# A change to a kernel

A Trainium2 kernel in raw Bass. Each change is traced through the code before it is run; then its result is given, and at the end why.

## The inputs

From the reference program:

~~~python
kernel_name = 'mk_early_fusion_d1_tok_img4096_r4_9c5c8c'
~~~

The reference program's inputs, by name, type and shape:

~~~text
x: float32 [16, 128, 64, 2]
txt: float32 [16, 77, 1024]
L0_tok_log_dt: float32 [128]
L0_tok_B: float32 [128, 64, 2]
L0_tok_inv_A_real: float32 [128, 64]
L0_tok_A_imag: float32 [128, 64]
L0_attn_Wqkv: float32 [1024, 1088]
L0_attn_Wo: float32 [1024, 1024]
L0_ffn_base_W: float32 [1024, 1024]
L0_ffn_base_b: float32 [1024]
L0_ffn_router_W: float32 [15, 1024]
L0_ffn_router_b: float32 [15]
L0_ffn_A: float32 [8, 16, 1024]
L0_ffn_B: float32 [8, 1024, 16]
L0_ffn_expert_map: int32 [15]
~~~

## The kernel

This version passes the check below. Parts that the changes do not touch are left out, as marked.

~~~python
import math
from contextlib import ExitStack
import numpy as np
import concourse.bass as bass
from concourse import mybir
F32, F32R, I32 = mybir.dt.float32, mybir.dt.float32r, mybir.dt.int32
ALU, ACT, AX = mybir.AluOpType, mybir.ActivationFunctionType, mybir.AxisListType
SEQS, CH, STATES = 16, 128, 64
TXT, DM = 77, 1024
S = CH + TXT
TOK = SEQS * S
HEADS, HD = 32, 32
KC = DM // 128
# ... lines 14 to 16 left out
AH = DM // 128
ROUND = 1.5 * 2.0 ** 23
TWO_PI = 6.28318
HCH = 16
MIX_STEPS = CH // HCH
QRING = 3
PAIRS = SEQS // 2
PT = 2 * S
# ... lines 25 to 28 left out
TILES = [(0, 0, CH), (0, CH, TXT), (1, 0, CH), (1, CH, TXT)]
# ... lines 30 to 41 left out
def wait_apart(eng, sem, count, met, met_count=1):
# ... lines 43 to 49 left out
    def __init__(self, eng, sem, base=0, met=None):
        self.eng, self.sem, self.base, self.n, self.met = eng, sem, base, 0, met
# ... lines 52 to 54 left out
    def wait(self, apart=False):
# ... lines 56 to 67 left out
def rsqrt_step(nc, k, y, v, t):
    if k == 0:
        return nc.vector.tensor_scalar(y.bitcast(I32), v.bitcast(I32), -0.5, RSQRT_GUESS, ALU.mult, ALU.add)
# ... lines 71 to 74 left out
    return nc.vector.scalar_tensor_tensor(out=y, in0=t, scalar=1.5, in1=y, op0=ALU.add, op1=ALU.mult)
# ... lines 76 to 78 left out
def exp_exact(nc, link, y, x, n, r):
    v = nc.vector
    link(v.tensor_scalar(n, x, 1.0 / math.log(2.0), ROUND, ALU.mult, ALU.add))
    link(v.tensor_scalar(n, n, ROUND, None, ALU.subtract))
    link(v.scalar_tensor_tensor(out=r, in0=n, scalar=-0.693359375, in1=x, op0=ALU.mult, op1=ALU.add))
    link(v.scalar_tensor_tensor(out=r, in0=n, scalar=0.693359375 - math.log(2.0), in1=r, op0=ALU.mult, op1=ALU.add))
    link(v.tensor_scalar(y, r, 1.0 / 5040, None, ALU.mult))
    for k in (6, 5, 4, 3, 2, 1):
        link(v.scalar_tensor_tensor(out=y, in0=y, scalar=1.0 / math.factorial(k), in1=r, op0=ALU.add, op1=ALU.mult))
    link(v.tensor_scalar(n.bitcast(I32), n, 2.0 ** 23, 127 * 2.0 ** 23, ALU.mult, ALU.add))
    link(v.scalar_tensor_tensor(out=y, in0=y, scalar=1.0, in1=n, op0=ALU.add, op1=ALU.mult))
def mixer_block(nc, ctx, io, W):
    def sb(name, shape, dt=F32):
        return ctx.enter_context(nc.sbuf_tensor(name, shape, dt))
    def sem(name):
# ... lines 94 to 108 stand in the diff
        else:
            home = W["ht"][:, 2 * half + step % 2, :]
        return home.rearrange("p (h b) -> p h b", h=HCH // 2)
    BANKS_STEP = HCH // 4
    HALF = HCH // 2
    ps = [ctx.enter_context(nc.psum_tensor(f"mix_ps{i}", [128, 4, 128], F32)) for i in range(BANKS_STEP)]
    arg = [ctx.enter_context(nc.psum_tensor(f"mix_arg{i}", [128, HALF, 128], F32)) for i in range(2)]
    par_loaded, steps_loaded, x_loaded = sem("par_loaded"), sem("steps_loaded"), sem("x_loaded")
    ident_loaded, txt_copied = sem("ident_loaded"), sem("txt_copied")
    w_loaded, wqkv_copied = [sem(f"w_loaded{i}") for i in range(3)], sem("wqkv_copied")
# ... lines 119 to 124 stand in the diff
    frac_ready, wave_ready = sem("frac_ready"), sem("wave_ready")
    q_ready, x2_ready, x_ready = sem("q_ready"), sem("x2_ready"), sem("x_ready")
    mix_done, y_copied = sem("mix_done"), sem("y_copied")
    y_stored, w2_copied = [sem("y_stored0"), sem("y_stored1")], sem("w2_copied")
    LDT_IAR, BRE, BIM, AIM = par[:, 0:2], par[:, 2], par[:, 3], par[:, 4]
    DT, ARE, RE, TURNS, DRE, DIM_ = (small[:, i] for i in range(6))
    early = X2[:, 1].rearrange("p h a c -> p (h a c)")[:, 0:10 * CH].rearrange("p (i h) -> p i h", h=CH)
    TH, F_D, SIN1, SIN2, T0, T1, T2, T3, INV, T4 = (early[:, i] for i in range(10))
    DT_ARE, PAIR0, PAIR1 = small[:, 0:2], early[:, 4:6], early[:, 6:8]
    G1, G2 = tab[:, 0], tab[:, 3]
    ROWS = 64
    splits = [X[:, 1].rearrange("p h a c -> p (h a c)")[:, i * MIX_STEPS * ROWS:(i + 1) * MIX_STEPS * ROWS]
              .rearrange("p (s r) -> p s r", r=ROWS) for i in range(2)]
    PIECES = KC + 1
    h_rows = io["h_dram"].rearrange("(c s) (a b) -> a c s b", s=S, b=128)
# ... lines 140 to 146 stand in the diff
    scratch = tab[:, 1].rearrange("p h a -> p (h a)")
    st = scratch[:, 0:24].rearrange("p (c a b) -> p c a b", c=2, a=2)
    mvt = scratch[:, 24:28].rearrange("p (c a) -> p c a", c=2)
    rs, rt, ve = (scratch[:, 28 + 2 * i:30 + 2 * i] for i in range(3))
    txt_done = sem("txt_done")
    with nc.Block() as block:
        @block.sync
# ... lines 154 to 161 stand in the diff
            for dst, name in ((xre, "x_re"), (xim, "x_im")):
                for half in halves:
                    sp.dma_start(dst[half], io[name]).then_inc(x_loaded, 16)
            sp.dma_start(io["wqkv_dram"], io["Wqkv"]).then_inc(wqkv_copied, 16)
            sp.dma_start(io["h_dram"].rearrange("(c s) d -> c s d", s=S)[:, CH:S, :], io["txt"]).then_inc(txt_copied, 16)
            for step in range(MIX_STEPS):
                if step == 0:
                    sp.wait_ge(wqkv_copied, 16)
                    for n in range(PIECES // 3):
                        cols = slice(3 * n * DM, (3 * n + 3) * DM)
                        sp.dma_start(W["wq_lo"][:, cols].bitcast(F32), io["wqkv_dram"][:, cols]).then_inc(w_loaded[n], 16)
                if step == 1:
                    for dst, name in (("base_dram", "base_WT"), ("arw_dram", "ARW")):
                        sp.dma_start(io[dst], io[name]).then_inc(w2_copied, 16)
                if step == FINE - 1:
                    sp.wait_ge(q_ready, 2 * FINE)
                    for c in range(2):
                        sp.dma_start(W["ht"][0:TXT, 2 * c + 1, :], io["txt"][c]).then_inc(W["h_loaded"][2 * c + 1], 16)
                sp.wait_ge(y_copied, BANKS_STEP * (step + 1))
                for a in range(AH if step < LAST else SP_LAST):
                    sp.dma_start(h_rows[a][:, step * HCH:(step + 1) * HCH, :], Y[a * SEQS:(a + 1) * SEQS, step % 2]).then_inc(y_stored[step % 2], 16)
            for q in y_stored:
                sp.wait_ge(q, STORED_STEP * MIX_STEPS // 2)
            for c in range(2):
                sp.dma_start(W["ht"][0:CH, 2 * c, :], io["h_dram"][c * S:c * S + CH, :]).then_inc(W["h_loaded"][2 * c], 16)
            sp.wait_ge(txt_copied, 16)
            sp.wait_ge(w2_copied, 32)
        @block.scalar
        def _(act):
            def half_of(x, half):
                return x[:, HALF * half:HALF * half + HALF, :]
            def round_turns(step, half):
# ... lines 194 to 200 stand in the diff
                nc.scalar.activation(q, q, ACT.Sin, scale=-TWO_PI).then_inc(wave_ready, 1)
            def magnitudes(step):
                for half in range(2):
                    act.wait_ge(re_done, 2 * step + half + 1)
                    if step == LAST:
                        act.wait_ge(x_ready, MIX_STEPS // 2)
                        act.wait_ge(x2_ready, MIX_STEPS // 2)
# ... lines 208 to 233 stand in the diff
            def hi_piece(k):
                act.wait_ge(w_loaded[k // 3], 16)
                nc.scalar.activation(piece(W["wq_hi"], k), piece(W["wq_lo"], k).bitcast(F32), ACT.Copy).then_inc(w_hi, 1)
            def copy_out(step, q):
                if q == 0 and step == 1:
                    act.wait_ge(tab_ready, 2)
                elif q == 0 and step >= 2:
                    act.wait_ge(y_stored[step % 2], STORED_STEP * (step // 2))
                act.wait_ge(mix_done, step * BANKS_STEP + q + 1)
                nc.scalar.activation(Y[:, step % 2, 4 * q:4 * q + 4, :], ps[q][:], ACT.Copy).then_inc(y_copied, 1)
# ... lines 244 to 251 left out
            for step in range(MIX_STEPS):
                more = step + 2 < MIX_STEPS
# ... lines 254 to 266 left out
            act.wait_ge(y_copied, BANKS_STEP * MIX_STEPS)
            for a in range(SP_LAST, AH):
                act.dma_start(h_rows[a][:, LAST * HCH:CH, :], Y[a * SEQS:(a + 1) * SEQS, LAST % 2]).then_inc(y_stored[LAST % 2], 16)
        @block.vector
        def _(dve):
            one = Chain(dve, chain)
            link, free = one.done, one.issued
            v = nc.vector
            free(v.memset(X[:, 1].rearrange("p h a c -> p (h a c)")[:, 0:2 * MIX_STEPS * ROWS], 0.0))
            dve.wait_ge(par_loaded, 16)
            exp_exact(nc, link, DT_ARE, LDT_IAR, PAIR0, PAIR1)
            link(v.tensor_scalar(ARE, ARE, -1.0, None, ALU.mult))
            v.tensor_tensor(RE, ARE, DT, ALU.mult).then_inc(re_ready, 1)
# ... lines 280 to 300 stand in the diff
            def fraction(step):
                for half in range(2):
                    hs = slice(HALF * half, HALF * half + HALF)
                    dve.wait_ge(rounded, 2 * step + half + 1)
                    q = Q[:, step % QRING, hs]
                    v.scalar_tensor_tensor(out=q, in0=q, scalar=ROUND, in1=arg[half][:], op0=ALU.subtract, op1=ALU.subtract).then_inc(frac_ready, 1)
            def inputs(step):
                hs = slice(step * HCH, (step + 1) * HCH)
                if step == 0:
                    one.wait()
                    dve.wait_ge(x_loaded, 16 * X_LOADS)
                if step == 1:
                    dve.wait_ge(split_turned, 2)
                if step >= 2:
                    dve.wait_ge(mix_done, (step - 1) * BANKS_STEP)
                dve.wait_ge(tab_ready, 1 if step < MIX_STEPS // 2 else 2)
                v.tensor_tensor(X[:, step % 2], xre[:, hs].unsqueeze(2).to_broadcast((128, HCH, AH, SEQS)),
                                G1[:, hs].unsqueeze(3).to_broadcast((128, HCH, AH, SEQS)), ALU.mult).then_inc(x_ready, 1)
                v.tensor_tensor(X2[:, step % 2], xim[:, hs].unsqueeze(2).to_broadcast((128, HCH, AH, SEQS)),
                                G2[:, hs].unsqueeze(3).to_broadcast((128, HCH, AH, SEQS)), ALU.mult).then_inc(x2_ready, 1)
            def waves(step):
                dve.wait_ge(wave_ready, step + 1)
                for half in range(2):
# ... lines 324 to 330 stand in the diff
            link(v.reciprocal(INV, T2))
            link(v.tensor_scalar(INV, INV, 2.0, None, ALU.mult))
# ... lines 333 to 341 stand in the diff
            link(v.tensor_tensor(T1, T1, SIN2, ALU.mult))
            free(v.tensor_tensor(T2, T0, ARE, ALU.mult))
            free(v.tensor_tensor(T3, T1, AIM, ALU.mult))
            free(v.tensor_tensor(TH, T1, ARE, ALU.mult))
            link(v.tensor_tensor(T4, T0, AIM, ALU.mult))
            free(v.tensor_tensor(T2, T2, T3, ALU.add))
            link(v.tensor_tensor(TH, TH, T4, ALU.subtract))
            free(v.tensor_tensor(T2, T2, INV, ALU.mult))
            link(v.tensor_tensor(T3, TH, INV, ALU.mult))
            free(v.tensor_tensor(T0, BRE, T2, ALU.mult))
            free(v.tensor_tensor(T1, BIM, T3, ALU.mult))
            free(v.tensor_tensor(TH, BRE, T3, ALU.mult))
            link(v.tensor_tensor(T4, BIM, T2, ALU.mult))
            free(v.tensor_tensor(DRE, T0, T1, ALU.subtract))
            link(v.tensor_tensor(DIM_, TH, T4, ALU.add))
            def tables(part, link, free):
                hs = slice(part * CH // 2, (part + 1) * CH // 2)
                t1, t2, t3 = tab[:, 1, hs], tab[:, 2, hs], tab[:, 3, hs]
                ta, tc, td, te = (Y[:, 1].rearrange("p h b -> p (h b)")[:, i * 512:(i + 1) * 512].rearrange("p (h a) -> p h a", a=AH) for i in range(4))
                dre, dim = (z[:, hs].unsqueeze(2).to_broadcast((128, CH // 2, AH)) for z in (DRE, DIM_))
                free(v.tensor_tensor(t1, t1, t3, ALU.mult))
                link(v.tensor_tensor(t2, t2, t3, ALU.mult))
                free(v.tensor_tensor(ta, dre, t1, ALU.mult))
                free(v.tensor_tensor(tc, dim, t2, ALU.mult))
                free(v.tensor_tensor(td, dre, t2, ALU.mult))
# ... lines 367 to 373 stand in the diff
            waves(0)
            tables(1, link, free)
            one.wait()
            for step in range(LAST):
                inputs(step + 1)
                if step + 2 < MIX_STEPS:
                    fraction(step + 2)
                waves(step + 1)
            for c in range(2):
                dve.wait_ge(W["h_loaded"][2 * c + 1], 16)
                x = W["ht"][0:TXT, 2 * c + 1, :]
                free(v.bn_stats(st[0:TXT, c, 0, :], x[:, 0:512]))
                link(v.bn_stats(st[0:TXT, c, 1, :], x[:, 512:1024]))
                link(v.bn_aggr(mvt[0:TXT, c, :], st[0:TXT, c].rearrange("p a b -> p (a b)")))
            link(v.tensor_scalar(ve[0:TXT], mvt[0:TXT, :, 1], EPS, None, ALU.add))
            for k in range(RSQRT_LINKS):
                link(rsqrt_step(nc, k, rs[0:TXT], ve[0:TXT], rt[0:TXT]))
            for c in range(2):
                x = W["ht"][0:TXT, 2 * c + 1, :]
                v.tensor_scalar(x, x, mvt[0:TXT, c, 0:1], rs[0:TXT, c:c + 1], ALU.subtract, ALU.mult).then_inc(txt_done, 1)
# ... lines 394 to 397 left out
        def _(pe):
            def powers(step, half, kind, done):
                rows = slice(step % 2 * ROWS, step % 2 * ROWS + ROWS)
                for i in range(2):
                    last = nc.tensor.matmul(arg[half][:, 4 * i:4 * i + 4, :], args_w[rows, kind, step // 2, :],
                                            steps_r[half][rows, i * 512:(i + 1) * 512], start=True, stop=True)
# ... lines 404 to 411 left out
            def mix(step, q):
                pe.wait_ge(q_ready, 2 * step + q // 2 + 1)
                if step >= 1:
                    pe.wait_ge(y_copied, BANKS_STEP * (step - 1) + q + 1)
                for j in range(4 * q, 4 * q + 4):
                    for x, first in ((X, True), (X2, False)):
                        last = nc.tensor.matmul(ps[q][:, j % 4, :], x[:, step % 2, j].rearrange("p a c -> p (a c)"),
                                                Q[:, step % QRING, j, :], start=first, stop=not first)
                last.then_inc(mix_done, 1)
            pe.wait_ge(ident_loaded, 16)
            for i in range(2):
                pe.wait_ge(split_ready, i + 1)
# ... lines 424 to 439 stand in the diff
                mix(step, 0)
                if step + 2 < MIX_STEPS:
                    for half in range(2):
                        turns(step + 2, half)
                for q in (1, 2):
                    mix(step, q)
                if step + 2 < MIX_STEPS:
                    for half in range(2):
                        decay(step + 2, half)
                mix(step, 3)
def attention_block(nc, ctx, io, W):
    def sb(name, shape, dt=F32):
        return ctx.enter_context(nc.sbuf_tensor(name, shape, dt))
    def pb(name, shape):
        return ctx.enter_context(nc.psum_tensor(name, shape, F32))
    def sem(name):
        return ctx.enter_context(nc.semaphore(name))
    ident = W["ident"]
    wq = [W["wq_hi"][:, 0:KC * DM].rearrange("p (k m) -> p k m", k=KC), W["wq_lo"][:, 0:KC * DM].rearrange("p (k m) -> p k m", k=KC)]
    wkv = [w[:, KC * DM:(KC + 1) * DM].rearrange("p (k m) -> p k m", k=KC) for w in (W["wq_hi"], W["wq_lo"])]
    ht = W["ht"]
    stats, mv = sb("stats", [128, 4, 2, 6]), sb("mv", [128, 4, 2])
    rstd, rtmp, veps = sb("rstd", [128, 4]), sb("rtmp", [128, 4]), sb("veps", [128, 4])
    xT = [sb("xT_hi", [128, KC, PT], F32R), sb("xT_lo", [128, KC, PT], F32R)]
    q_hi, q_lo = sb("q_hi", [128, 2, PT], F32R), sb("q_lo", [128, 2, PT], F32R)
    QR = 3 * HD + 4
    Qs = sb("Qs", [128, 2, GH, PT], F32R)
    Ks = sb("Ks", [128, 2, 2, S + 1], F32R)
    crow = sb("crow", [128, 16 + 4 * (S + 1)])
    vT = sb("vT", [128, PT])
    V0, V1 = sb("V0", [128, 2, HD]), sb("V1", [128, 2, HD])
    mask = sb("mask", [128, 2 * 128])
    P = sb("P", [128, 2, GH, CH + S])
    nmax, den, rden = (sb(n, [128, 2, 2, 2, 4]) for n in ("nmax", "den", "rden"))
    PTR = sb("PTR", [128, 2, GH, S + TXT])
    PT0, PT1 = PTR[:, :, :, 0:S], PTR[:, :, :, S:S + TXT]
    att = sb("att", [128, 2, 2, S])
# ... lines 477 to 509 left out
        at = (slot - LN_SLOT) % SLOTS * GH + i - after
        return LN_AT.index(at) if at in LN_AT else None
# ... lines 512 to 517 left out
    def last_in(banks, bank):
        return max(i for i in range(KC) if banks[i] == bank)
# ... lines 520 to 529 left out
    def wo_piece(last, slot, i, after=0):
        turn = GH * slot + i - after + (GH * SLOTS if last is None else 0)
        return SPLIT_AT.index(turn) if last in (True, None) and turn in SPLIT_AT else None
# ... lines 533 to 536 left out
    def out_half(slot, i, after=0):
        at = GH * slot + i - OUT_FROM - after
        return (at // KC, at % KC) if 0 <= at < HALVES * KC else (None, None)
    def part_of(w, n):
        if MAIN[n] == "kv":
            return w[:, KC * DM:(KC + 1) * DM].rearrange("p (k m) -> p k m", k=KC)
        j = MAIN[n][1]
        return w[:, 0:KC * DM].rearrange("p (k m) -> p k m", k=KC)[:, :, 128 * j:128 * j + 128]
    def wo_stage(n):
        return ht[:, n % WO_RING, :].rearrange("p (k m) -> p k m", k=KC)
    def half_of(x, half):
        return x[:, half * KC // 2:(half + 1) * KC // 2, :]
# ... lines 549 to 565 left out
    with nc.Block() as block:
        @block.sync
        def _(sp):
            def load_h(p, s):
                c, t0, n = TILES[s]
                r0 = p * PT + (c * S + t0)
                sp.dma_start(ht[0:n, s, :], io["h_dram"][bass.ds(r0, n), :]).then_inc(h_loaded[s], 16)
# ... lines 573 to 579 left out
            def store_att(p, j):
                g, b = j // 2, j % 2
                sp.wait_ge(att_copied, 8 * p + j + 1)
                dst = io["att_dram"].rearrange("(k p) t -> p k t", p=128)[:, 2 * g:2 * g + 2, bass.ds(p * PT + b * S, S)]
                sp.dma_start(dst, att[:, b, :, :]).then_inc(att_stored[b], 16)
# ... lines 585 to 595 left out
            def load_res(t):
                sp.dma_start(ht[:, RES_SLOT[t], :], io["h_dram"][t * 128:(t + 1) * 128, :]).then_inc(res_loaded[t], 16)
            def store_res(t):
                sp.wait_ge(half_read, 2 * t + 2)
                sp.dma_start(io["h_dram"][t * 128:(t + 1) * 128, :], ht[:, RES_SLOT[t], :]).then_inc(res_stored, 16)
# ... lines 601 to 641 left out
            sp.dma_start(crow[96:100, :], io["rows"]).then_inc(const_loaded, 16)
# ... lines 643 to 650 left out
        def _(pe):
            def scores(p, j, i):
# ... lines 653 to 662 left out
                bank, q = sc[i % 2], Qs[0:QR, g % 2, i, b * S:(b + 1) * S]
                nc.tensor.matmul(bank[:, 0:CH], q[:, 0:CH], Ks[0:QR, g // 2, b, 0:CH], start=True, stop=True)
                nc.tensor.matmul(bank[0:TXT, CH:CH + S + 1], q[:, CH:S], Ks[0:QR, g // 2, b, :],
                                 start=True, stop=True).then_inc(scores_done, 1)
            def turn(p, j, i):
# ... lines 668 to 670 left out
                bank, src = pt[i % 2], P[:, j % 2, i, :]
                nc.tensor.transpose(bank[:, 0:CH], src[:, 0:CH], ident[:])
                nc.tensor.transpose(bank[:, CH:S], src[0:TXT, CH:2 * CH], ident[0:TXT, 0:TXT])
                nc.tensor.transpose(bank[0:TXT, S:S + TXT], src[0:TXT, 2 * CH:CH + S],
                                    ident[0:TXT, 0:TXT]).then_inc(transposed, 1)
            def values(p, j):
# ... lines 677 to 681 left out
                for q in range(4):
                    rows = slice(32 * q, 32 * q + 32)
                    nc.tensor.matmul(o[rows, 0:2 * S], V0[:, b, :], PT0[:, j % 2, q:q + 5:4, :], start=True, stop=False)
                for q in range(4):
                    rows = slice(32 * q, 32 * q + 32)
                    last = nc.tensor.matmul(o[rows, 0:2 * S].rearrange("p (c t) -> p c t", c=2)[:, :, CH:S],
                                            V1[0:TXT, b, :], PT1[0:TXT, j % 2, q:q + 5:4, :], start=False, stop=True)
                last.then_inc(av_done, 1)
            def three(out, w, cols, i):
                for m, (a, x) in enumerate(((0, 0), (0, 1), (1, 0))):
# ... lines 692 to 773 left out
        def _(act):
            def exp_head(p, j, i):
                act.wait_ge(scores_biased, 64 * p + 8 * j + i + 1)
                for t, (rows, cols) in enumerate(((slice(0, CH), slice(0, CH)), (slice(0, TXT), slice(CH, CH + S)))):
                    at = (rows, j % 2, i // 4, t, slice(i % 4, i % 4 + 1))
                    last = nc.scalar.activation(P[rows, j % 2, i, cols], P[rows, j % 2, i, cols], ACT.Exp, scale=-1.0,
                                                bias=nmax[at], accum_out=den[at])
                last.then_inc(exp_done, 1)
            def a_hi(t):
# ... lines 783 to 785 left out
                nc.scalar.activation(aT[t % 2][0], W["at"][:, t % 2], ACT.Copy).then_inc(ta_hi, 1)
            def hi_ln(p, i):
                act.wait_ge(ln_turned, KC * p + i + 1)
                nc.scalar.activation(xT[0][:, i, :], pr[banks_of(p)[i]][:, 0:PT], ACT.Copy).then_inc(ln_hi, 1)
            def hi_part(p, slot):
                what, src = MAIN[slot], pr[MAIN_BANK[slot]]
                act.wait_ge(main_done, SLOTS * p + slot + 1)
                if what == "kv":
# ... lines 794 to 798 left out
                    nc.scalar.activation(vT[96:128, :], src[96:128, 0:PT], ACT.Copy).then_inc(main_hi, 1)
                else:
                    k = what[1]
                    wait_count(act, q_stacked[k % 2], 16 * STACKS * (4 * p + k // 2))
                    nc.scalar.activation(q_hi[:, k % 2, :], src[:, 0:PT], ACT.Copy, scale=-SCALE).then_inc(main_hi, 1)
            def body(p, first, last):
                for slot, main, sj, tj, aj in slots(p, first, last):
                    for i in range(GH):
# ... lines 807 to 816 left out
                        if k is not None:
                            act.wait_ge(wo_loaded[k // 2], 16)
                            nc.scalar.activation(half_of(part_of(W["wq_hi"], k // 2), k % 2), half_of(wo_stage(k // 2), k % 2),
                                                 ACT.Copy).then_inc(wo_hi, 1)
                        if last is None and GH * slot + i in A_HI_AT:
                            a_hi(A_HI_AT.index(GH * slot + i))
                        if i == 6 and aj is not None:
# ... lines 824 to 826 left out
                            nc.scalar.activation(att[:, j % 2].rearrange("p c t -> p (c t)"), av[:, 0:2 * S], ACT.Copy).then_inc(att_copied, 1)
# ... lines 828 to 834 left out
        def _(pool):
            def apply_ln(p, s):
# ... lines 837 to 840 left out
                nc.gpsimd.tensor_scalar(ht[0:n, s, :], ht[0:n, s, :], mv[0:n, s, 0:1], rstd[0:n, s:s + 1],
                                        ALU.subtract, ALU.mult).then_inc(xn_ready, 1)
# ... lines 843 to 861 left out
            nc.gpsimd.tensor_copy(Qs[96:100].rearrange("p s h t -> p (s h) t"),
                                  crow[96:100, 0:16].unsqueeze(2).to_broadcast((4, 16, PT))).then_inc(rows_ready, 1)
# ... lines 864 to 868 left out
        def _(dve):
# ... lines 870 to 884 left out
            def a_lo(t, half):
                dve.wait_ge(ta_hi, t + 1)
                v.tensor_tensor(half_of(aT[t % 2][1], half), half_of(W["at"][:, t % 2], half), half_of(aT[t % 2][0], half).bitcast(F32),
                                ALU.subtract).then_inc(ta_lo, 1)
            def add_half(half):
# ... lines 890 to 892 left out
                v.tensor_tensor(ht[:, RES_SLOT[t], cols], pr[half % BANKS][:, 0:512], ht[:, RES_SLOT[t], cols], ALU.add).then_inc(half_read, 1)
            def lo_ln(p, i):
                dve.wait_ge(ln_hi, KC * p + i + 1)
                v.tensor_tensor(xT[1][:, i, :], pr[banks_of(p)[i]][:, 0:PT], xT[0][:, i, :].bitcast(F32), ALU.subtract).then_inc(ln_read, 1)
            def lo_part(p, slot):
                what, src = MAIN[slot], pr[MAIN_BANK[slot]]
                dve.wait_ge(main_hi, SLOTS * p + slot + 1)
                if what == "kv":
                    rows = src[HD:2 * HD, 0:PT].rearrange("p (b t) -> p b t", b=2)
# ... lines 902 to 905 left out
                else:
                    k = what[1]
                    v.scalar_tensor_tensor(out=q_lo[:, k % 2, :], in0=src[:, 0:PT], scalar=-SCALE,
                                           in1=q_hi[:, k % 2, :].bitcast(F32), op0=ALU.mult, op1=ALU.subtract).then_inc(main_read, 1)
# ... lines 910 to 931 left out
            def ln_apply(p, s, link, tiles=1):
# ... lines 933 to 935 left out
                v.tensor_scalar(ht[0:n, s, :], ht[0:n, s, :], mv[0:n, s, 0:1], rstd[0:n, s:s + 1],
                                ALU.subtract, ALU.mult).then_inc(xn_ready, tiles)
            def body(p, first, last):
                link = Chain(dve, chain, CHAINS * (p + 1) - TEXT_CHAINS if last is False else 0, const_ready)
                for slot, main, sj, tj, aj in slots(p, first, last):
                    for i in range(GH):
# ... lines 942 to 953 left out
                        if k is not None:
                            dve.wait_ge(wo_hi, k + 1)
                            hi, lo = (half_of(part_of(W[w], k // 2), k % 2) for w in ("wq_hi", "wq_lo"))
                            v.tensor_tensor(lo, half_of(wo_stage(k // 2), k % 2), hi.bitcast(F32), ALU.subtract).then_inc(wo_lo, 1)
# ... lines 958 to 993 left out
def mlp_block(nc, ctx, io, W):
    def sb(name, shape, dt=F32):
        return ctx.enter_context(nc.sbuf_tensor(name, shape, dt))
    def pb(name):
        return ctx.enter_context(nc.psum_tensor(name, [128, 512], F32))
    def sem(name):
        return ctx.enter_context(nc.semaphore(name))
# ... lines 1001 to 1009 left out
        half = (k - KC) * KC // 2
# ... lines 1011 to 1019 left out
    base_b, rout_b = W["ht"][:, 3, :], sb("rout_b", [128, ROUTES])
    emap, emapf, sel_map = sb("emap", [128, ROUTES], I32), sb("emapf", [128, ROUTES]), sb("sel_map", [128, EXPERTS, ROUTES])
    at, a_loaded = W["at"], W["a_loaded"]
# ... lines 1023 to 1057 left out
    def rows(u, par):
# ... lines 1059 to 1063 left out
    with nc.Block() as block:
        @block.sync
        def _(sp):
# ... lines 1067 to 1069 left out
            def load_res(t, par, n):
                sp.dma_start(rows(t, par)[0:n, :], io["h_dram"][bass.ds(row0(t), n), :]).then_inc(r_loaded[par], 16)
# ... lines 1072 to 1080 left out
            def body(t, par, half_t, n, n1, n2):
# ... lines 1082 to 1090 left out
                sp.dma_start(io["out"][bass.ds(row0(t), n), :], rows(t, par)[0:n, :]).then_inc(out_stored[par], 16)
# ... lines 1092 to 1098 left out
        def _(pe):
            def three(bank, n, lhs, w, cols, K, start=True, stop=True, between=None, between_at=KC // 2, reopen=False):
                for k in range(K):
                    if k == between_at and between is not None:
                        between()
                    for m, (a, b) in enumerate(((0, 0), (0, 1), (1, 0))):
                        last = nc.tensor.matmul(bank[0:n, 0:cols.stop - cols.start], lhs[a][:, k, 0:n], w[b][:, k, cols],
# ... lines 1106 to 1111 left out
            def attn_out(t, par, n, between=None):
# ... lines 1113 to 1119 left out
                three(wo_ps[0], n, a, wo, slice(0, 512), KC, between=(lambda: pe.wait_ge(a_lo, 1)) if first else None)
                if between is not None:
                    between()
                three(wo_ps[1], n, a, wo, slice(512, 1024), KC).then_inc(wo_done, 1)
# ... lines 1124 to 1130 left out
            def body(t, par, half_t, n, n1, n2):
# ... lines 1132 to 1136 left out
                three(base_ps[0], n, xT, w2, slice(*CHUNKS[0]), KC, between=lambda: pe.wait_ge(xT_lo, 2 * t + 2)).then_inc(ar_done, 1)
# ... lines 1138 to 1146 left out
                three(base_ps[1], n, xT, w2, slice(*CHUNKS[1]), KC, stop=False)
                three(base_ps[2], n, xT, w2, slice(*CHUNKS[2]), KC, stop=False, between_at=TURN_AT, between=turns)
# ... lines 1149 to 1151 left out
                zz = [q[:, 0:n].unsqueeze(1) for q in zT]
                for i, (bank, (at_col, cols)) in enumerate(zip(base_ps, OUT_AT)):
                    three(bank[:, at_col:at_col + cols.stop - cols.start], n, zz, wB, cols, 1, start=False, reopen=(i == 0)).then_inc(base_done, 1)
# ... lines 1155 to 1160 left out
        def _(act):
            def x_hi(t, n):
                for half in range(2):
                    act.wait_ge(xT_done, 2 * t + half + 1)
                    src = x_ps[half][:, :].rearrange("p (q t) -> p q t", q=4)[:, :, 0:n]
                    nc.scalar.activation(xT[0][:, 4 * half:4 * half + 4, 0:n], src, ACT.Copy).then_inc(xT_hi, 1)
            def a_first(half, done):
                k = slice(half * KC // 2, (half + 1) * KC // 2)
                nc.scalar.activation(aT[0][:, 0, k, :], at[:, 0, k, :], ACT.Copy).then_inc(done, 1)
            def a_split(half_t, t, par, n):
                act.wait_ge(a_loaded[par], 16 * half_t + 16)
                wait_count(act, wo_done, t - 1)
                nc.scalar.activation(aT[0][:, par, :, 0:n], at[:, par, :, 0:n], ACT.Copy).then_inc(a_hi, 1)
            def body(t, par, half_t, n, n1, n2):
                act.wait_ge(logits_ready, t + 1)
                nc.scalar.activation(ex[0:n], lg[0:n], ACT.Exp, bias=nm[0:n, 0:1], accum_out=dn[0:n, 0:1]).then_inc(exp_ready, 1)
                act.wait_ge(zT_done, t + 1)
                nc.scalar.activation(zT[0][:, 0:n], z_ps[:, 0:n], ACT.Copy).then_inc(zT_hi, 1)
# ... lines 1179 to 1186 left out
            for k in range(PIECES):
                act.wait_ge(w_loaded[k], 16)
                nc.scalar.activation(w2_part(w_hi, k), raw(k), ACT.Copy).then_inc(hi_split, 1)
# ... lines 1190 to 1192 left out
        def _(pool):
            def add_bias(t, par, n):
                pool.wait_ge(x_ready, t + 1)
                nc.gpsimd.tensor_tensor(rows(t, par)[0:n, :], rows(t, par)[0:n, :], base_b[0:n, :], ALU.add).then_inc(biased, 1)
# ... lines 1197 to 1204 left out
        def _(dve):
            v = nc.vector
            def residual_ln(t, par, half_t, n, link):
                dve.wait_ge(r_loaded[par], 16 * half_t + 16)
                if attends(t):
                    dve.wait_ge(wo_done, t + 1)
                    link.done(v.tensor_tensor(h2[0:n, par, 0:512], wo_ps[0][0:n, :], h2[0:n, par, 0:512], ALU.add))
                    v.tensor_tensor(h2[0:n, par, 512:1024], wo_ps[1][0:n, :], h2[0:n, par, 512:1024], ALU.add).then_inc(wo_read, 1)
                    dve.wait_ge(wo_read, t + 1)
                x = rows(t, par)
# ... lines 1215 to 1217 left out
                link.done(v.tensor_scalar(veps[0:n], mv[0:n, 1:2], EPS, None, ALU.add))
                rsqrt_newton(nc, link.done, rstd[0:n], veps[0:n], rtmp[0:n])
                wait_count(dve, xT_done, 2 * t)
                v.tensor_scalar(xn[0:n, :], x[0:n, :], mv[0:n, 0:1], rstd[0:n, 0:1], ALU.subtract, ALU.mult).then_inc(x_ready, 1)
            def lo_first(half, ready, done):
                k = slice(half * KC // 2, (half + 1) * KC // 2)
                dve.wait_ge(ready, 1)
                v.tensor_tensor(aT[1][:, 0, k, :], at[:, 0, k, :], aT[0][:, 0, k, :].bitcast(F32), ALU.subtract).then_inc(done, 1)
            def att_lo(t, par, n):
                dve.wait_ge(a_hi, t + 1)
                v.tensor_tensor(aT[1][:, par, :, 0:n], at[:, par, :, 0:n], aT[0][:, par, :, 0:n].bitcast(F32), ALU.subtract).then_inc(a_lo, 1)
            def x_lo(t, n, half):
                dve.wait_ge(xT_hi, 2 * t + half + 1)
                src = x_ps[half][:, :].rearrange("p (q t) -> p q t", q=4)[:, :, 0:n]
                c = slice(4 * half, 4 * half + 4)
                v.tensor_tensor(xT[1][:, c, 0:n], src, xT[0][:, c, 0:n].bitcast(F32), ALU.subtract).then_inc(xT_lo, 1)
            def add_base(t, par, n, i):
                at_col, cols = OUT_AT[i]
                dve.wait_ge(base_done, 3 * t + i + 1)
                x = rows(t, par)[0:n, cols]
                return v.tensor_tensor(x, base_ps[i][0:n, at_col:at_col + cols.stop - cols.start], x, ALU.add)
            def router(t, n, link):
                dve.wait_ge(ar_done, t + 1)
                link.done(v.tensor_tensor(lg[0:n], ar_ps[0:n, ER:ER + ROUTES], rout_b[0:n], ALU.add), apart=True)
# ... lines 1242 to 1246 left out
                link.done(v.tensor_tensor(er[0:n], ex[0:n], er[0:n], ALU.subtract))
                link.done(v.tensor_tensor(wsel[0:n], er[0:n].unsqueeze(1).to_broadcast((n, EXPERTS, ROUTES)), sel_map[0:n], ALU.mult))
                link.done(v.tensor_reduce(w8[0:n], wsel[0:n], AX.X, ALU.add))
# ... lines 1250 to 1252 left out
                v.scalar_tensor_tensor(out=z[0:n].rearrange("p (e r) -> p e r", e=EXPERTS),
                                       in0=ar_ps[0:n, 0:ER].rearrange("p (e r) -> p e r", e=EXPERTS), scalar=rd[0:n, 0:1],
                                       in1=w8[0:n].unsqueeze(2).to_broadcast((n, EXPERTS, RANK)), op0=ALU.mult, op1=ALU.mult).then_inc(z_ready, 1)
            def body(t, par, half_t, n, n1, n2):
# ... lines 1257 to 1263 left out
                v.tensor_tensor(zT[1][:, 0:n], z_ps[:, 0:n], zT[0][:, 0:n].bitcast(F32), ALU.subtract).then_inc(zT_lo, 1)
# ... lines 1265 to 1280 left out
            for k in range(PIECES):
                dve.wait_ge(hi_split, k + 1)
                v.tensor_tensor(w2_part(w_lo, k), raw(k), w2_part(w_hi, k).bitcast(F32), ALU.subtract).then_inc(lo_split, 1)
# ... lines 1284 to 1293 left out
def build(nc, io):
    with ExitStack() as whole:
        W = {"ident": whole.enter_context(nc.sbuf_tensor("ident", [128, 128], F32))}
        W["ht"] = whole.enter_context(nc.sbuf_tensor("ht", [128, 4, DM], F32))
        W["h_loaded"] = [whole.enter_context(nc.semaphore(f"h_loaded{i}")) for i in range(4)]
        for n in ("wq_hi", "wq_lo"):
            W[n] = whole.enter_context(nc.sbuf_tensor(n, [128, (KC + 1) * DM], F32R))
        with ExitStack() as ctx:
            mixer_block(nc, ctx, io, W)
        W["at"] = whole.enter_context(nc.sbuf_tensor("at", [128, 2, KC, 128], F32))
        W["a_loaded"] = [whole.enter_context(nc.semaphore(f"a_loaded{i}")) for i in range(2)]
# ... lines 1305 to 1308 left out
def constants():
    f = np.float32
    base = 2.0 ** (-2.0 ** (-(math.log2(HEADS) - 3)))
    slopes = (base ** np.arange(1, HEADS + 1, dtype=np.float64)).astype(f)
    hi = (((slopes.view(np.uint32) + np.uint32(0x800)) & np.uint32(0xFFFFF000))).view(f)
    lo = slopes - hi
    rows = np.zeros((4, 16 + 4 * (S + 1)), f)
    for slot in range(2):
        for late in range(2):
            g = slot + 2 * late
            rows[2 * late, slot * GH:(slot + 1) * GH] = hi[g * GH:(g + 1) * GH]
            rows[2 * late + 1, slot * GH:(slot + 1) * GH] = lo[g * GH:(g + 1) * GH]
    pos = np.zeros((2, 2, S + 1), f)
    pos[:, :, :S] = -np.arange(S, dtype=f)
    zero = np.zeros_like(pos[0])
    for late in range(2):
# ... lines 1325 to 1342 stand in the diff
        "rows": rows,
    }
def kernel(**inputs):
    import concourse.bacc as bacc
    from concourse.bass_utils import run_bass_kernel_spmd
    g = {k: np.asarray(v) for k, v in inputs.items()}
    x, wqkv = g["x"], g["L0_attn_Wqkv"]
    arw = np.zeros((DM, 144), np.float32)
    arw[:, 0:ER] = g["L0_ffn_A"].reshape(ER, DM).T
    arw[:, ER:ER + ROUTES] = g["L0_ffn_router_W"].T
    laid = {
# ... lines 1354 to 1356 left out
        "par": np.concatenate([np.stack([np.broadcast_to(g["L0_tok_log_dt"], (64, CH)), g["L0_tok_inv_A_real"].T,
                                         g["L0_tok_B"][..., 0].T, g["L0_tok_B"][..., 1].T, g["L0_tok_A_imag"].T], 1)] * 2, 0),
        "Wqkv": np.concatenate([wqkv[:, 0:DM].reshape(KC, 128, KC, 4, HD).transpose(1, 0, 2, 4, 3).reshape(128, KC * DM),
                                wqkv[:, [*[DM + i % HD for i in range(3 * HD)], *range(DM + HD, DM + 2 * HD)]]
                                .reshape(KC, 128, 128).transpose(1, 0, 2).reshape(128, DM)], 1),
        "Wo": g["L0_attn_Wo"].reshape(KC, 128, KC, 128).transpose(2, 1, 0, 3),
# ... lines 1363 to 1365 left out
        "ARW": arw.reshape(KC, 128, 144).transpose(1, 0, 2),
        "BT": g["L0_ffn_B"].transpose(0, 2, 1).reshape(ER, DM),
# ... lines 1368 to 1371 left out
    arrays, io = {}, {}
    for name, a in laid.items():
        a = np.ascontiguousarray(a)
        arrays[f"in_{name}"] = a
        io[name] = nc.dram_tensor(f"in_{name}", a.shape, mybir.dt.from_np(a.dtype), kind="ExternalInput").ap()
    io["h_dram"] = nc.dram_tensor("h_dram", (TOK, DM), F32, kind="Internal").ap()
    io["att_dram"] = nc.dram_tensor("att_dram", (DM, TOK), F32, kind="Internal").ap()
    io["wqkv_dram"] = nc.dram_tensor("wqkv_dram", (128, (KC + 1) * DM), F32, kind="Internal").ap()
    io["base_dram"] = nc.dram_tensor("base_dram", (DM, DM), F32, kind="Internal").ap()
    io["arw_dram"] = nc.dram_tensor("arw_dram", (128, KC, ARW), F32, kind="Internal").ap()
    io["out"] = nc.dram_tensor("out_0", (TOK, DM), F32, kind="ExternalOutput").ap()
    build(nc, io)
    r = run_bass_kernel_spmd(nc, [arrays], core_ids=[0])
    return r.results[0]["out_0"].reshape(SEQS, S, DM)
~~~

## The check

Each version is built for the chip and then run in the instruction-level simulator with its race detector on. The run must end, and the outputs must be finite and agree with the reference within bounds. A version can fail by a data race, a semaphore race, a deadlock, NaN or inf, wrong values, a read of memory that it has not written, or a refusal by the build. The simulator fills memory that was never written with NaN and refuses most reads of bytes that still belong to an earlier tile.

## Change 1, to the kernel above

~~~diff
--- before.py
+++ after.py
@@ -94,15 +94,20 @@
         return ctx.enter_context(nc.semaphore(name))
     xre, xim = sb("xre", [128, CH, SEQS]), sb("xim", [128, CH, SEQS])
     par = sb("par", [128, 5, CH])
-    avals, phase = sb("avals", [128, AH]), sb("phase", [128, 7])
+    phase = sb("phase", [128, 4])
     small = sb("small", [128, 6, CH])
     tab = sb("tab", [128, 4, CH, AH])
     steps_raw = [W["ht"][:, 2 * i + 1, :] for i in range(2)]
     steps_r = [W["wq_hi"][:, (KC - 1 + i) * DM:(KC + i) * DM] for i in range(2)]
+    steps_a = sb("steps_a", [128, 2, HCH * AH], F32R)
     args_w = sb("args_w", [128, 2, MIX_STEPS // 2, 128], F32R)
     Q = sb("Q", [128, QRING, HCH, 128])
     X, X2 = sb("X", [128, 2, HCH, AH, SEQS]), sb("X2", [128, 2, HCH, AH, SEQS])
     Y = sb("Y", [128, 2, HCH, 128])
+    def tab_half(i, j):
+        return tab[:, i].rearrange("p h a -> p (h a)").rearrange("p (k j c) -> p j k c", j=2, c=HCH * AH)[:, j]
+    def tab_bank(k):
+        return ps[k][:]
     def mag_b(step, half):
         if step == MIX_STEPS - 1:
             home = (xre, xim)[half][:, 0:CH // 2, :].rearrange("p h c -> p (h c)")
@@ -119,6 +124,7 @@
     w_hi, w_lo = sem("w_hi"), sem("w_lo")
     chain, mag_ready = sem("mix_dve_chain"), sem("mag_ready")
     table_loaded, table_ready, split_ready, split_turned, args_ready = (sem(n) for n in ("table_loaded", "table_ready", "split_ready", "split_turned", "args_ready"))
+    tab_args, tab_rounded, tab_decay = sem("tab_args"), sem("tab_rounded"), sem("tab_decay")
     turns_done, rounded, re_done = sem("turns_done"), sem("rounded"), sem("re_done")
     re_ready, tanh_ready, base_turns = sem("re_ready"), sem("tanh_ready"), sem("base_turns")
     ph_ready, sin_ready, tab_ready = sem("ph_ready"), sem("sin_ready"), sem("tab_ready")
@@ -140,7 +146,8 @@
     def piece(dst, k):
         return dst[:, k * DM:(k + 1) * DM]
     STORED_STEP = 16 * AH
-    STEPS_LOADS, X_LOADS = 2, 4
+    X_LOADS = 4
+    PHASES, COARSE = 3, 2 * HCH * AH
     LAST = MIX_STEPS - 1
     FINE = LAST - 1
     SP_LAST = 5
@@ -154,8 +161,8 @@
         def _(sp):
             halves = (slice(0, 64), slice(64, 128))
             sp.dma_start(par[:], io["par"]).then_inc(par_loaded, 16)
-            for dst, name in ((avals, "avals"), (phase, "phase")):
-                sp.dma_start(dst[:], io[name]).then_inc(steps_loaded, 16)
+            sp.dma_start(phase[:], io["phase"]).then_inc(steps_loaded, 16)
+            sp.dma_start(W["ht"][:, 0, 0:COARSE], io["steps"][:, 2 * DM:2 * DM + COARSE]).then_inc(table_loaded, 16)
             for i in range(2):
                 sp.dma_start(steps_raw[i], io["steps"][:, i * DM:(i + 1) * DM]).then_inc(table_loaded, 16)
             sp.dma_start(W["ident"][:], io["ident"]).then_inc(ident_loaded, 16)
@@ -194,7 +201,7 @@
                 act.wait_ge(turns_done, 2 * step + half + 1)
                 if step >= QRING:
                     act.wait_ge(mix_done, (step - QRING + 1) * BANKS_STEP)
-                nc.scalar.activation(half_of(Q[:, step % QRING], half), arg[half][:], ACT.Identity, bias=phase[:, 6:7]).then_inc(rounded, 1)
+                nc.scalar.activation(half_of(Q[:, step % QRING], half), arg[half][:], ACT.Identity, bias=phase[:, 3:4]).then_inc(rounded, 1)
             def wave(step):
                 q = Q[:, step % QRING]
                 act.wait_ge(frac_ready, 2 * step + 2)
@@ -208,26 +215,32 @@
                     elif step >= 2:
                         act.wait_ge(q_ready, 2 * (step - 2) + half + 1)
                     nc.scalar.activation(mag_b(step, half), arg[half][:], ACT.Exp).then_inc(mag_ready, 1)
-            act.wait_ge(table_loaded, 32)
+            act.wait_ge(table_loaded, 48)
+            nc.scalar.activation(steps_a[:].rearrange("p i c -> p (i c)"), W["ht"][:, 0, 0:COARSE], ACT.Copy).then_inc(table_ready, 1)
             for i in range(2):
                 nc.scalar.activation(steps_r[i], steps_raw[i], ACT.Copy).then_inc(table_ready, 1)
+            act.wait_ge(re_ready, 1)
+            nc.scalar.activation(TH, RE, ACT.Tanh, scale=0.5).then_inc(tanh_ready, 1)
             for i in range(2):
                 act.wait_ge(split_turned, i + 1)
                 nc.scalar.activation(args_w[:, i], ps[i][:], ACT.Copy).then_inc(args_ready, 1)
-            act.wait_ge(steps_loaded, 16 * STEPS_LOADS)
+            act.wait_ge(tab_args, 1)
+            for j in range(2):
+                nc.scalar.activation(tab_half(3, j), tab_bank(j), ACT.Exp).then_inc(tab_decay, 1)
+            act.wait_ge(steps_loaded, 16)
             for half in range(2):
                 round_turns(0, half)
-            act.wait_ge(re_ready, 1)
-            nc.scalar.activation(TH, RE, ACT.Tanh, scale=0.5).then_inc(tanh_ready, 1)
+            for n, i in enumerate((2, 1)):
+                act.wait_ge(tab_args, 2 + n)
+                for j in range(2):
+                    nc.scalar.activation(tab_half(i, j), tab_bank(2 * (i - 1) + j), ACT.Identity, bias=phase[:, 3:4]).then_inc(tab_rounded, 1)
             act.wait_ge(ph_ready, 1)
             nc.scalar.activation(SIN1, F_D, ACT.Sin, scale=-TWO_PI / 2).then_inc(sin_ready, 1)
             nc.scalar.activation(SIN2, F_D, ACT.Sin, scale=-TWO_PI).then_inc(sin_ready, 1)
-            for i in (1, 2):
-                act.wait_ge(ph_ready, 1 + i)
-                nc.scalar.activation(tab[:, i], tab[:, i], ACT.Sin, scale=-TWO_PI, bias=phase[:, 2 * i + 1:2 * i + 2]).then_inc(sin_ready, 1)
+            for n, i in enumerate((2, 1)):
+                act.wait_ge(ph_ready, 3 + 2 * n)
+                nc.scalar.activation(tab[:, i], tab[:, i], ACT.Sin, scale=-TWO_PI).then_inc(sin_ready, 1)
             wave(0)
-            act.wait_ge(ph_ready, 4)
-            nc.scalar.activation(tab[:, 3], tab[:, 3], ACT.Exp).then_inc(sin_ready, 1)
             magnitudes(0)
             for half in range(2):
                 round_turns(1, half)
@@ -280,21 +293,15 @@
             link(v.tensor_tensor(TURNS, AIM, DT, ALU.mult))
             v.tensor_scalar(TURNS, TURNS, 1.0 / (2.0 * math.pi), None, ALU.mult).then_inc(base_turns, 1)
             dve.wait_ge(base_turns, 1)
-            dve.wait_ge(steps_loaded, 16 * STEPS_LOADS)
+            dve.wait_ge(steps_loaded, 16)
             dve.wait_ge(re_ready, 1)
-            free(v.tensor_copy(splits[0][:, :, 2 * HCH:2 * HCH + 1], phase[:, 0:1].unsqueeze(1).to_broadcast((128, MIX_STEPS, 1))))
+            free(v.tensor_copy(splits[0][:, :, 2 * HCH:2 * HCH + PHASES], phase[:, 0:PHASES].unsqueeze(1).to_broadcast((128, MIX_STEPS, PHASES))))
             for of, z in zip(splits, (TURNS, RE)):
                 z = z.rearrange("p (s h) -> p s h", h=HCH)
                 link(v.tensor_copy(of[:, :, 0:HCH].bitcast(F32R), z))
                 v.tensor_tensor(of[:, :, HCH:2 * HCH], z, of[:, :, 0:HCH], ALU.subtract).then_inc(split_ready, 1)
             link(v.tensor_scalar(F_D, TURNS, ROUND, None, ALU.add))
             v.scalar_tensor_tensor(out=F_D, in0=F_D, scalar=ROUND, in1=TURNS, op0=ALU.subtract, op1=ALU.subtract).then_inc(ph_ready, 1)
-            tb, ab = TURNS.unsqueeze(2).to_broadcast((128, CH, AH)), avals[:].unsqueeze(1).to_broadcast((128, CH, AH))
-            link(v.tensor_tensor(tab[:, 0], tb, ab, ALU.mult))
-            for i in (1, 2):
-                link(v.tensor_scalar(tab[:, i], tab[:, 0], phase[:, 2 * i:2 * i + 1], ROUND, ALU.add, ALU.add))
-                v.scalar_tensor_tensor(out=tab[:, i], in0=tab[:, i], scalar=ROUND, in1=tab[:, 0], op0=ALU.subtract, op1=ALU.subtract).then_inc(ph_ready, 1)
-            v.tensor_tensor(tab[:, 3], RE.unsqueeze(2).to_broadcast((128, CH, AH)), ab, ALU.mult).then_inc(ph_ready, 1)
             def lo_piece(k):
                 dve.wait_ge(w_hi, k + 1)
                 v.tensor_tensor(piece(W["wq_lo"], k), piece(W["wq_lo"], k).bitcast(F32), piece(W["wq_hi"], k).bitcast(F32), ALU.subtract).then_inc(w_lo, 1)
@@ -324,7 +331,6 @@
                     hs = slice(HALF * half, HALF * half + HALF)
                     dve.wait_ge(mag_ready, 2 * step + half + 1)
                     v.tensor_tensor(Q[:, step % QRING, hs], Q[:, step % QRING, hs], mag_b(step, half), ALU.mult).then_inc(q_ready, 1)
-            fraction(0)
             free(v.tensor_tensor(T2, ARE, ARE, ALU.mult))
             link(v.tensor_tensor(T3, AIM, AIM, ALU.mult))
             link(v.tensor_tensor(T2, T2, T3, ALU.add))
@@ -333,9 +339,15 @@
             dve.wait_ge(tanh_ready, 1)
             link(v.tensor_scalar(T0, TH, -1.0, 1.0, ALU.mult, ALU.add))
             link(v.reciprocal(T0, T0))
+            link(v.scalar_tensor_tensor(out=T0, in0=TH, scalar=2.0, in1=T0, op0=ALU.mult, op1=ALU.mult))
+            fraction(0)
+            for n, i in enumerate((2, 1)):
+                for j in range(2):
+                    dve.wait_ge(tab_rounded, 2 * n + j + 1)
+                    v.scalar_tensor_tensor(out=tab_half(i, j), in0=tab_half(i, j), scalar=ROUND, in1=tab_bank(2 * (i - 1) + j),
+                                           op0=ALU.subtract, op1=ALU.subtract).then_inc(ph_ready, 1)
             dve.wait_ge(sin_ready, 2)
             free(v.tensor_tensor(T2, SIN1, SIN1, ALU.mult))
-            link(v.scalar_tensor_tensor(out=T0, in0=TH, scalar=2.0, in1=T0, op0=ALU.mult, op1=ALU.mult))
             link(v.tensor_scalar(T1, T0, 1.0, None, ALU.add))
             link(v.scalar_tensor_tensor(out=T2, in0=T2, scalar=-2.0, in1=T1, op0=ALU.mult, op1=ALU.mult))
             free(v.tensor_tensor(T0, T0, T2, ALU.add))
@@ -367,7 +379,8 @@
                 link(v.tensor_tensor(te, dim, t1, ALU.mult))
                 free(v.tensor_tensor(G1[:, hs], ta, tc, ALU.subtract))
                 v.scalar_tensor_tensor(out=G2[:, hs], in0=td, scalar=-1.0, in1=te, op0=ALU.mult, op1=ALU.subtract).then_inc(tab_ready, 1)
-            dve.wait_ge(sin_ready, 5)
+            dve.wait_ge(sin_ready, 4)
+            dve.wait_ge(tab_decay, 2)
             tables(0, link, free)
             fraction(1)
             inputs(0)
@@ -424,16 +437,28 @@
                 for k in range(MIX_STEPS // 2):
                     last = nc.tensor.transpose(ps[i][:, k, :], splits[i][:, 2 * k:2 * k + 2, :].rearrange("p s r -> p (s r)"), W["ident"][:])
                 last.then_inc(split_turned, 1)
+            def coarse(kind, i, bank):
+                for step in range(MIX_STEPS):
+                    rows = slice(step % 2 * ROWS, step % 2 * ROWS + ROWS)
+                    last = nc.tensor.matmul(ps[bank + step % 2][:, step // 2, :], args_w[rows, kind, step // 2, :], steps_a[rows, i, :],
+                                            start=True, stop=True)
+                last.then_inc(tab_args, 1)
             pe.wait_ge(args_ready, 2)
-            pe.wait_ge(table_ready, 2)
+            pe.wait_ge(table_ready, 1)
+            coarse(1, 0, 0)
+            pe.wait_ge(table_ready, 3)
             for half in range(2):
                 turns(0, half)
+            coarse(0, 1, 2)
+            pe.wait_ge(tab_decay, 2)
+            coarse(0, 0, 0)
             for half in range(2):
                 decay(0, half)
             for half in range(2):
                 turns(1, half)
             for half in range(2):
                 decay(1, half)
+            pe.wait_ge(ph_ready, 5)
             for step in range(MIX_STEPS):
                 pe.wait_ge(x_ready, step + 1)
                 pe.wait_ge(x2_ready, step + 1)
@@ -1325,18 +1350,19 @@
         both = np.stack([pos[0] if late == 0 else zero, pos[0] if late == 1 else zero])
         rows[2 * late:2 * late + 2, 16:] = both.reshape(-1)
     k, p = np.arange(256)[None, :] - 128, np.arange(128)[:, None]
-    steps = np.zeros((2, 64, HCH, 128), f)
+    steps, coarse = np.zeros((2, 64, HCH, 128), f), np.zeros((2, 64, 2, HCH, AH), f)
     for h in range(HCH):
         steps[:, h, h] = steps[:, HCH + h, h] = np.arange(128, dtype=f)
+        coarse[:, h, :, h] = coarse[:, HCH + h, :, h] = 128 * np.arange(AH, dtype=f)
     steps[:, 2 * HCH] = 1
-    phase = np.zeros((128, 7), f)
-    phase[:, 6] = ROUND
+    for i in range(2):
+        coarse[:, 2 * HCH + 1 + i, i] = 1
+    phase = np.zeros((128, 4), f)
     for i, (top, low) in enumerate(((0.25, 0), (0.25, 0.5), (0, 0.25))):
-        phase[0:64, 2 * i], phase[64:128, 2 * i] = top, low
-        phase[:, 2 * i + 1] = phase[:, 2 * i] * TWO_PI
+        phase[0:64, i], phase[64:128, i] = top, low
+    phase[:, 3] = ROUND
     return {
-        "steps": steps.reshape(128, HCH * 128),
-        "avals": np.broadcast_to(128 * np.arange(AH, dtype=f), (128, AH)).copy(),
+        "steps": np.concatenate([steps.reshape(128, HCH * 128), coarse.reshape(128, 2 * HCH * AH)], 1),
         "phase": phase,
         "ident": np.eye(128, dtype=f),
         "mask": np.where(k > p, f(1e30), f(0)).astype(f),
~~~

### Trace

1. Hunks in order.
 - Allocations: `avals` removed; `phase` [128,7] becomes [128,4]; `steps_a` [128,2,128] F32R added; helpers `tab_half` and `tab_bank` (views of `tab` and `ps`).
 - Semaphores `tab_args`, `tab_rounded`, `tab_decay` added; constants `PHASES`=3, `COARSE`=256.
 - Sync: one `phase` load; a third `table_loaded` load into `W["ht"][:,0,0:256]`.
 - Scalar: rounding bias at `phase[:,3:4]`; `steps_a` copy; Tanh moved up; Exp and rounding now read `ps`; Sin loses its bias.
 - Vector: three phase columns into `splits[0]`; table arithmetic removed; `fraction(0)` and the T0 product moved; four fraction ops on `tab_half`; waits `sin_ready` 4 and `tab_decay` 2.
 - Tensor: `coarse` called three times into ps[0..3]; wait `ph_ready` 5 before mixing.
 - Host: constants `steps` widened, `phase` re-indexed.

2. Does SBUF still fit? Bytes per partition: ident 512, ht 16384, wq_hi and wq_lo 73728, xre and xim 16384, par 2560, small 3072, tab 16384, steps_a 1024, args_w 8192, Q 24576, X and X2 32768, Y 16384, phase 16. The total is 211984. The Trainium skill gives about 208 KiB usable, or 212992, leaving 1008 bytes. The old total was 211004. It fits, narrowly; any small builder constants must fit in the remainder. `at` is entered after the mixer's stack closes.

3. Do the layouts agree? `tab_half(i,j)` splits 1024 columns as (k=4, j=2, c=128) and gives [128,4,128], the shape of `ps[k][:]`. `coarse` writes step s to `ps[bank + s%2][:, s//2, :]`. Step 0 is bank+0 row 0, step 5 is bank+1 row 2, step 7 is bank+1 row 3. Column 128*(2k+j)+c is then h = 16s + c//8, a = c%8, matching `coarse[:, h, :, h]` flattened as (i, HCH, AH). The source slice 2048:2304 follows HCH*128 = 2048 columns. The layouts agree.

4. Do the phases reach the right table? `splits[0]` rows 32, 33, 34 get phase columns 0, 1, 2. Fine steps have a 1 only at row 32. Coarse i=0 has a 1 at row 33, (0.25, 0.5), and i=1 at row 34, (0, 0.25). The calls `coarse(0,1,2)` and `coarse(0,0,0)` put those in banks 2,3 and 0,1. `tab_bank(2*(i-1)+j)` reads 2,3 for tab 2 and 0,1 for tab 1. The former table i used phase 2*i, the same pairs. For kind 1, rows 32 to 34 of `splits[1]` are zero from the memset, so the decay has no offset.

5. Is the Sin argument still right without the bias? Formerly n - t with bias 2πφ gave sin(2π(t+φ)). Now the bank holds t+φ, the op gives round - (t+φ), and scale -TWO_PI gives the same angle, within ±π. Hi and lo rows of TURNS both multiply 128a, so precision is that of the fine steps. The Exp reads RE*128a, as before.

6. Staging in ht slot 0: who else touches it? `mag_b(0,0)` writes slot 0 from the Scalar engine. Its ancestors include `tab_args` ≥ 1, which PE increments after `table_ready` ≥ 1, the completion of the `steps_a` copy. The overwrite is ordered. `steps_raw` uses slots 1 and 3, so there is no overlap. `table_loaded` has 3*16 = 48, exactly the wait; `steps_loaded` has 16.

7. PE against PSUM. Transposes used ps[0], ps[1]; ACT copied them, `args_ready` 2, then `coarse(1,0,0)` writes there. ACT waits `tab_args` 1, reads both, `tab_decay` 2. PE meanwhile runs `turns(0)` on `arg` and `coarse(0,1,2)` on ps[2], ps[3], first use. Only after `pe.wait_ge(tab_decay, 2)` does `coarse(0,0,0)` rewrite ps[0], ps[1].
 Row tiles: even steps use rows 0-63, odd ones 64-127. The Trainium skill's tensor-engine tiling rule, quoted on its PSUM page, says different row tiles may not access one bank at once. `ps[bank + step % 2]` sends each row tile to its own bank, so no two share one. Repeated `start=True` clears bits only; every column is a complete one-matmul group, so nothing is lost.

8. ACT against DVE on `ps`. ACT rounds ps[2] and increments `tab_rounded` to 1; DVE reads ps[2] while ACT reads ps[3]. At 3, DVE reads ps[0] while ACT reads ps[1]. Separate banks each time. The op takes in0 from SBUF and in1 from PSUM, so the limit of one PSUM tensor input holds. In `tab`, halves j=0 and j=1 are disjoint interleaved runs of 128 columns.

9. Can mixing overwrite a bank still being read? `ph_ready` is 1 from F_D and 2..5 from the four ops, all on DVE. PE waits 5 before the first `mix`, and DVE's reads followed ACT's. This closes it for all four banks.

10. Sin waits: tab 2 needs `ph_ready` 3, tab 1 needs 5; each value comes from that table's second half. Sin increments: SIN1, SIN2, tab 2, tab 1 make 4. `tables(0)` waits for 4 and `tab_decay` 2, covering t1, t2, t3. `tab[:,0]` is now first written as G1, and nothing printed reads it before.

11. Deadlock? ACT: copies, Tanh on `re_ready` (DVE posts it before the splits), args_w, Exp, `round_turns(0)`, rounding, SIN, Sin. PE reaches `coarse(0,0,0)` before `decay(0)`, so `tab_args` 3 does not need `fraction(0)`. DVE passes Tanh, then `rounded` 2, `tab_rounded` 4, then `sin_ready` 2, which needs only `ph_ready` 1. ACT's wait for `ph_ready` 3 follows its own four roundings. No cycle in the printed lines; the internal waits of `turns` and `decay` are left out.

12. T0 reorder: the product needs TH (`tanh_ready`) and linked T0; it is a `link` itself. T1 reads it later, and T2's free write precedes a link before T2 is read. INV already consumed the old T2. TH is `early` 0, outside PAIR0 and PAIR1, so Tanh running earlier hits no scratch of `exp_exact`.

13. Weighing: every count and bank closes. The riskiest new access is the second fill of ps[0], ps[1], closed by `pe.wait_ge(tab_decay, 2)`; its reuse by `mix` is closed by `pe.wait_ge(ph_ready, 5)`. The remaining doubt is the margin of 1008 SBUF bytes. A pass is expected.

Verdict before the run: it passes the check (chance of passing: 88 in 100).

### Result

The version passed the check. It also gave the right result on a Trainium2 chip.

## Why change 1 passed

A near version failed with a data race:

~~~text
PsumBankConflict: PSUM bank conflict (core 0): PE WRITE(mix_ps0) and the earlier PE WRITE(mix_ps0) both use PSUM bank 0, partitions 0-31, and nothing orders them: the earlier instruction is PE instruction #9 and engine PE is only synchronized with PE instructions through #8. PSUM collision: two Tensor Engine matmuls from different row tiles (stationary operands at SBUF partitions 0 and 64, tiling mode 64x128) write the same PSUM bank quadrant (partitions 0-127 and 0-127) without ordering. The PE array runs different row tiles of one tiling mode concurrently; on trn2 this is NRT error 1004 (PSUM_COLLISION) at 4 or more fp32 columns per matmul and silently wrong sums at 1-2 columns.
[cut]
~~~

From that version to this one:

~~~diff
--- before.py
+++ after.py
@@ -106,7 +106,7 @@
     Y = sb("Y", [128, 2, HCH, 128])
     def tab_half(i, j):
-        return tab[:, i].rearrange("p h a -> p (h a)")[:, j * 512:(j + 1) * 512]
+        return tab[:, i].rearrange("p h a -> p (h a)").rearrange("p (k j c) -> p j k c", j=2, c=HCH * AH)[:, j]
     def tab_bank(k):
-        return ps[k][:].rearrange("p s c -> p (s c)")
+        return ps[k][:]
     def mag_b(step, half):
         if step == MIX_STEPS - 1:
@@ -441,5 +441,5 @@
                 for step in range(MIX_STEPS):
                     rows = slice(step % 2 * ROWS, step % 2 * ROWS + ROWS)
-                    last = nc.tensor.matmul(ps[bank + step // 4][:, step % 4, :], args_w[rows, kind, step // 2, :], steps_a[rows, i, :],
+                    last = nc.tensor.matmul(ps[bank + step % 2][:, step // 2, :], args_w[rows, kind, step // 2, :], steps_a[rows, i, :],
                                             start=True, stop=True)
                 last.then_inc(tab_args, 1)
~~~

The weak spot is `coarse`: its eight matmuls alternate row tiles, since `rows` starts at partition 0 for even steps and 64 for odd ones, and nothing orders neighbouring matmuls. `ps[bank + step % 2][:, step // 2, :]` gives each row tile its own bank: steps 0, 2, 4, 6 go to one and 1, 3, 5, 7 to the other.

The near version wrote `ps[bank + step // 4][:, step % 4, :]`, so steps 0 to 3 shared the first bank across both row tiles. Its message states the fault: different row tiles, stationary operands at partitions 0 and 64, both writing `mix_ps0` unordered. The pair is likely neighbouring steps of `coarse(1, 0, 0)`; the message names the earlier write only as PE instruction #9. The rule is in the message and on the Trainium skill's PSUM page: different row tiles of one tiling mode may not write the same PSUM bank quadrant without ordering.

The split by parity moves the tables' columns, so `tab_half` changes with it: step 2k+j sits in bank j, row k, matching the view `"p (k j c) -> p j k c"`.

Reuse of the banks is closed by `pe.wait_ge(tab_decay, 2)` before `coarse(0, 0, 0)` and `pe.wait_ge(ph_ready, 5)` before `mix`.

The trace in hindsight. The forecast was right. Step 7 decided it: it found the row-tile rule and the parity split that keeps to it; step 3 checked the matching layout.

Step 2 is false: "args_w 8192". The shape [128, 2, 4, 128] takes 4096 bytes per partition. "The total is 211984" should be 207888, "leaving 1008 bytes" should be 5104, and "The old total was 211004" should be 206908. Step 13 repeats it with "the margin of 1008 SBUF bytes".

The pass settles that doubt about space. It also settles for this run the internal waits of `turns` and `decay`, which step 11 marked as left out.

To carry over. When new matmuls of one tiling mode alternate between stationary operands at partitions 0 and 64, check that the two row tiles never write the same PSUM bank quadrant without ordering, and that the readers' views follow the resulting bank layout.
